# A change to a kernel

A Trainium2 kernel in raw Bass. Each change is traced through the code before it is run; then its result is given, and at the end why.

## The inputs

The reference program's inputs, by name, type and shape:

~~~text
L0_attn_x: float32 [1, 2048, 128]
L0_attn_ln_gamma: float32 [128]
L0_attn_ln_beta: float32 [128]
L0_attn_w_qkv: float32 [128, 384]
L0_attn_b_qkv: float32 [384]
L0_attn_w_out: float32 [128, 128]
L0_attn_b_out: float32 [128]
L0_ffn_ln1_g: float32 [128]
L0_ffn_ln1_b: float32 [128]
L0_ffn_ln2_g: float32 [128]
L0_ffn_ln2_b: float32 [128]
L0_ffn_Wq: float32 [128, 128]
L0_ffn_bq: float32 [128]
L0_ffn_Wk: float32 [128, 128]
L0_ffn_bk: float32 [128]
L0_ffn_Wv: float32 [128, 128]
L0_ffn_bv: float32 [128]
L0_ffn_Wo: float32 [128, 128]
L0_ffn_bo: float32 [128]
L0_ffn_Wr: float32 [128, 8]
L0_ffn_br: float32 [8]
L0_ffn_e_w1: float32 [8, 128, 512]
L0_ffn_e_b1: float32 [8, 512]
L0_ffn_e_w2: float32 [8, 512, 128]
L0_ffn_e_b2: float32 [8, 128]
L1_attn_W_in: float32 [128, 256]
L1_attn_conv_w: float32 [256, 1, 4]
L1_attn_conv_b: float32 [256]
L1_attn_W_x: float32 [256, 40]
L1_attn_W_dt: float32 [8, 256]
L1_attn_b_dt: float32 [256]
L1_attn_A_log: float32 [256, 16]
L1_attn_D: float32 [256]
L1_attn_W_out: float32 [256, 128]
L1_ffn_weight: float32 [128, 128]
L1_ffn_alpha: float32 [1]
L1_ffn_bias: float32 [128]
L2_attn_Wq: float32 [128, 128]
L2_attn_bq: float32 [128]
L2_attn_Wk: float32 [128, 128]
L2_attn_bk: float32 [128]
L2_attn_Wv: float32 [128, 128]
L2_attn_bv: float32 [128]
L2_attn_Wo: float32 [128, 128]
L2_attn_bo: float32 [128]
L2_attn_orf: float32 [32, 8]
L2_ffn_rW1: float32 [64, 128]
L2_ffn_rb1: float32 [64]
L2_ffn_ln_g: float32 [64]
L2_ffn_ln_b: float32 [64]
L2_ffn_rW2: float32 [8, 64]
L2_ffn_rb2: float32 [8]
L2_ffn_qW: float32 [8, 128, 128]
L2_ffn_qb: float32 [8, 128]
L2_ffn_kW: float32 [8, 128, 128]
L2_ffn_kb: float32 [8, 128]
L2_ffn_vW: float32 [8, 128, 128]
L2_ffn_vb: float32 [8, 128]
L2_ffn_oW: float32 [8, 128, 128]
L2_ffn_ob: float32 [8, 128]
L3_attn_conv_w: float32 [4, 1, 128]
L3_attn_conv_b: float32 [128]
L3_attn_Wp: float32 [128, 128]
L3_attn_bp: float32 [128]
L3_attn_Ws: float32 [128, 64]
L3_attn_bs: float32 [64]
L3_attn_A_log: float32 [64]
L3_attn_dt_log: float32 [64]
L3_attn_Wo: float32 [64, 128]
L3_attn_bo: float32 [128]
L3_ffn_W_router: float32 [128, 4]
L3_ffn_W1: float32 [4, 128, 512]
L3_ffn_b1: float32 [4, 512]
L3_ffn_Wo: float32 [512, 128]
L3_ffn_bo: float32 [128]
L3_ffn_ln_gamma: float32 [128]
L3_ffn_ln_beta: float32 [128]
~~~

## The kernel

This version passes the check below. Parts that the changes do not touch are left out, as marked.

~~~python
import concourse.bass as bass
from concourse import mybir
from contextlib import ExitStack
import numpy as np
F32 = mybir.dt.float32
BF16 = mybir.dt.bfloat16
ALU = mybir.AluOpType
ACT = mybir.ActivationFunctionType
X = mybir.AxisListType.X
P = 128
T = 2048
NT = T // P
NC = T // 512
H = 16
HD = P // H
NPAIR = H // 2
PARTS_Q = (2, 1, 0, 0, 0, 1)
NR = len(PARTS_Q)
ROWS_OF_Q = (slice(2, 5), slice(1, 6, 4), slice(0, 1))
ROWS_OF_K = (slice(0, 3), slice(4, 6), slice(3, 4))
ROWS = NR * HD
SCALE = HD ** -0.5
MASKED = -1e30
class Chain:
    def __init__(self, eng, sem):
        self.eng, self.sem, self.n = eng, sem, 0
    def __call__(self, ins):
        self.n += 1
        ins.then_inc(self.sem, 1)
        self.eng.wait_ge(self.sem, self.n)
# ... lines 31 to 49 left out
    def sem(self, name):
        s = self.nc.alloc_semaphore(name=f"{self.layer}{name}")
        self.sems.append(s)
        return s
# ... lines 54 to 61 left out
def head_order(v):
    return v.rearrange("c (p j d) -> c j d p", p=NPAIR, j=2)
def split_heads(v):
    return v.rearrange("c (j d p) -> c j d p", p=NPAIR, j=2)
def pair_order(v):
    return v.rearrange("c (p j d) -> c j p d", p=NPAIR, j=2)
def split_pairs(v):
    return v.rearrange("c (j p d) -> c j p d", p=NPAIR, j=2)
def pair_column(v):
    return v.rearrange("(p j d a) -> j p d a", p=NPAIR, j=2, a=1)
# ... lines 72 to 125 left out
                                        pattern=[[-1, P]], channel_multiplier=1).then_inc(zeroed, 1)
            pool.wait_ge(zeroed, 4)
class Attention:
    def __init__(self, c, ctx):
        sb, nc = c.sb, c.nc
        self.hi = sb(ctx, "part_hi", [P, T], BF16)
        self.mid = sb(ctx, "part_mid", [P, T], BF16)
        self.lo = sb(ctx, "part_lo", [P, T], BF16)
        self.kx = sb(ctx, "k_parts", [P, 2, NPAIR, T], BF16)
        self.v = sb(ctx, "v_and_ones", [P, 2, NT, H, HD + 1], F32)
        self.q = sb(ctx, "q_parts", [P, 3, NPAIR, P], BF16)
        self.prob = c.qk[:, :, :].rearrange("p a (b j k q) -> p (a b) j k q", b=2, j=2, k=2)
        self.mx = sb(ctx, "chunk_max", [P, H, NC], F32)
        self.negm = sb(ctx, "minus_max", [P, H], F32)
        self.rest = sb(ctx, "minus_max_rest", [P, 4, 4], F32)
        self.mparts = sb(ctx, "minus_max_parts", [P, 4, 2, 3, 2], BF16)
        self.mrow = sb(ctx, "minus_max_rows", [12, 4, P], BF16)
        self.oTs = sb(ctx, "out_channels", [P, 512], F32)
        self.out = sb(ctx, "out_and_denominators", [P, H, HD + 1], F32)
        self.rden = sb(ctx, "denominators", [P, H], F32)
        self.start = sb(ctx, "start_credit", [P, 7], F32)
        self.one = sb(ctx, "one", [P, 1], F32)
        self.ones = sb(ctx, "ones_rows", [3, T], BF16)
        self.wp = sb(ctx, "w_head_order", [P, 2, P], F32)
        self.q_dram = nc.dram_tensor(f"{c.layer}q_rows_dram", [2, NPAIR, HD, NR, T], BF16, kind="Internal").ap()
        self.k_rows_dram = nc.dram_tensor(f"{c.layer}k_rows_dram", [2, NPAIR, HD, NR, T], BF16, kind="Internal").ap()
        self.k_dram = nc.dram_tensor(f"{c.layer}k_parts_dram", [8, 2, NPAIR, HD, NR, T], BF16, kind="Internal").ap()
class AttentionConstants:
    FILLS = 3
    def __init__(self, c, at, buffers):
        self.c, self.at, self.buffers = c, at, buffers
        self.filled, self.ones_set = c.sem("attn_filled"), c.sem("attn_ones_set")
    def gpsimd(self):
        g, at = self.c.nc.gpsimd, self.at
        g.memset(at.ones[:, :], 1.0).then_inc(self.filled, 1)
        g.memset(at.v[:, :, :, :, :], 1.0).then_inc(self.filled, 1)
        g.memset(at.one[:, :], 1.0).then_inc(self.filled, 1)
    def wait(self, eng):
        eng.wait_ge(self.filled, self.FILLS)
    def sync(self, sp):
        self.wait(sp)
        at = self.at
        ones = at.ones[:, :].unsqueeze(1).to_broadcast([3, NPAIR, T])
        for k in range(self.buffers):
            for j in range(2):
                sp.dma_start(at.kx[64 * j + ROWS:64 * j + ROWS + 3, k, :, :], ones).then_inc(self.ones_set, 16)
    def sync_end(self, sp):
        sp.wait_ge(self.ones_set, 16 * 2 * self.buffers)
def store_rows(eng, dram, part, rows, stored):
    n = len(range(NR)[rows])
    for j in range(2):
# ... lines 177 to 184 stand in the diff
        n = len(range(NR)[ROWS_OF_K[which]])
        for j in range(2):
            eng.dma_start(at.k_dram[bass.ds(e, 1), j, :, :, ROWS_OF_K[which], :].rearrange("e p d n t -> (e p d) n t"),
                          part[64 * j:64 * j + 64, :].unsqueeze(1).to_broadcast([64, n, T])).then_inc(parts_stored, 16)
def load_keys(c, at, eng, buf, e, g, k_loaded):
    pairs = slice(2 * g, 2 * g + 2)
    for j in range(2):
        eng.dma_start(at.kx[64 * j:64 * j + ROWS, buf, pairs, :],
                      at.k_dram[bass.ds(e, 1), j, pairs].rearrange("e p d r t -> (e p) (d r) t").rearrange("p r t -> r p t")).then_inc(k_loaded, 16)
class Span:
    def __init__(self, causal):
        self.causal = causal
    def key_tiles(self, tile, u):
        return [kt for kt in (2 * u, 2 * u + 1) if not self.causal or kt <= tile]
    def steps(self, tile):
        return tile // 2 + 1 if self.causal else NT // 2
    def chunks(self, tile):
        return tile // 4 + 1 if self.causal else NC
    def width(self, tile, chunk):
        return P * (tile % 4 + 1) if self.causal and chunk == tile // 4 else 512
    def step_base(self, tile):
        return sum(4 * self.steps(i) for i in range(tile)) if self.causal else tile * (2 * NT)
    def max_base(self, tile):
        return sum(NPAIR * self.chunks(i) for i in range(tile)) if self.causal else tile * (NPAIR * NC)
class Ring:
    BANK0, BANKS = 4, 3
    def __init__(self, span, lead, tiles, routed):
        self.span, self.lead, self.late = span, lead, 2 if span.causal else 1
        self.tiles, self.routed = tiles, routed
        self.orders = [self.fills(i) for i in range(tiles + 1)]
        self.base = [self.BANKS if routed else 0]
        for order in self.orders:
            self.base.append(self.base[-1] + len(order))
        self.size = len(self.orders[1])
        assert not routed or self.base[1] == self.size and self.size % self.BANKS == 0
    def rows_in(self, g):
        ahead, group = divmod(g + self.lead - self.late, 4)
        return group, ahead
    def due(self, i, s):
        steps = self.span.steps(i)
        g, u = s // steps, s % steps
        names = []
        if u == min(2, steps - 1):
            group, ahead = self.rows_in(g)
            if self.routed or i + ahead < self.tiles:
                names.append(f"rows{group}")
        if i > 0 and s == min(4, 4 * steps - 2):
            names.append("out")
        if self.routed and s == 12:
            names.append("q")
        if self.routed and i > 0 and s in (14, 20):
            names.append("outT" if s == 14 else "proj")
        return names
    def fills(self, i):
        if i == self.tiles:
            return [(0, 0), (0, 1), "out", "outT", "proj"] if self.routed else ["out"]
        steps = 4 * self.span.steps(i)
        order = [(0, 0), (0, 1)]
        for s in range(steps):
            if s + 1 < steps:
                order += [(s + 1, 0), (s + 1, 1)]
            order += self.due(i, s)
        return order
    def place(self, i, name):
        return self.orders[i].index(name)
    def number(self, i, n):
        return self.base[i] + n if isinstance(i, int) else i * self.size + n
    def bank(self, i, n):
        return self.BANK0 + (self.base[i] + n if isinstance(i, int) else n) % self.BANKS
    def free_when(self, i, n):
        return self.number(i, n + 1)
    def read_when(self, i, n):
# ... lines 257 to 263 stand in the diff
    span = Span(tri is not None)
    ring = Ring(span, lead, tiles, routed is not None)
    SLOTS = 3
    oT = c.ps[:, 7, :]
    def first_pass_of(i, g):
        ahead, group = divmod(g + lead, G)
        return group, i + ahead
    def exists(tile):
        return routed is not None or tile < tiles
    def each_tile(eng, body):
        if not routed:
            for i in range(tiles):
                body(i)
            return tiles
        for i in range(2 * routed.least_rounds):
            body(i)
        rounds = eng.value_load(routed.rounds[0:1, 0:1], min_val=routed.least_rounds, max_val=tiles // 2)
        for r in range(routed.least_rounds, tiles // 2):
            with eng.If(rounds > r):
                body(2 * r)
                body(2 * r + 1)
        return rounds * 2
    def kx(tile):
        return at.kx[:, tile % 2 if routed else 0]
    def vx(tile):
        return at.v[:, tile % 2 if routed else 0]
    q_loaded = [c.sem(f"attn_q_loaded{k}") for k in range(2)]
    max_loaded = [c.sem(f"attn_max_loaded{g}") for g in range(G)]
    s1_ready, s1_read = c.sem("attn_s1_ready"), c.sem("attn_s1_read")
    s2_ready, s2_read, pv_done = c.sem("attn_s2_ready"), c.sem("attn_s2_read"), c.sem("attn_pv_done")
    negm_ready, mparts_ready = c.sem("attn_negm_ready"), c.sem("attn_mparts_ready")
    first_rows_turned, first_rows_copied = c.sem("attn_first_rows_turned"), c.sem("attn_first_rows_copied")
    oT_copied, oT_filled = c.sem("attn_oT_copied"), c.sem("attn_oT_filled")
    pool_chain, rden_ready, heads_ready = c.sem("attn_pool_chain"), c.sem("attn_rden_ready"), c.sem("attn_heads_ready")
    if routed:
        k_loaded = [[c.sem(f"attn_k_loaded{k}{g}") for g in range(G)] for k in range(2)]
        v_loaded = [c.sem(f"attn_v_loaded{k}") for k in range(2)]
        last_y_stored = c.sem("attn_last_y_stored")
        first_q_turned, first_q_copied = c.sem("attn_first_q_turned"), c.sem("attn_first_q_copied")
        qparts_ready, w_out_loaded, y_stored = c.sem("attn_qparts_ready"), c.sem("attn_w_out_loaded"), c.sem("attn_y_stored")
    QL = 16 * (2 * NR if routed else 2)
    KL = 16 * 2
    ML = 16 * 2
    VL = 16 * 2
    with nc.Block() as block:
        @block.sync
        def _(sp):
            def load_q(tile):
                slot, loaded = tile % SLOTS, q_loaded[tile % 2]
                if routed:
                    sp.wait_ge(qparts_ready, tile + 1)
                    for j in range(2):
                        for r, which in enumerate(PARTS_Q):
                            sp.dma_start(at.q[64 * j + r:64 * j + ROWS:NR, slot, :, :],
                                         routed.qparts[64 * j:64 * j + 64, which, :]).then_inc(loaded, 16)
                else:
                    for j in range(2):
                        sp.dma_start(at.q[64 * j:64 * j + ROWS, slot, :, :],
                                     at.q_dram[j].rearrange("p d r t -> (d r) p t")[:, :, tile * P:(tile + 1) * P]).then_inc(loaded, 16)
            def load_max(g, tile):
                for j in range(2):
                    sp.dma_start(at.q[64 * j + ROWS:64 * j + ROWS + 3, tile % SLOTS, 2 * g:2 * g + 2, :],
# ... lines 326 to 375 left out
            for g in range(lead - ring.late):
# ... lines 377 to 397 left out
        def _(pool):
# ... lines 399 to 404 left out
                    ins.then_inc(pool_chain, 1)
                    pool.wait_ge(pool_chain, self.k)
            def same(dst, src):
                ones = at.one[:, :] if len(src.shape) == 2 else at.one[:, :].unsqueeze(2)
                return g_.tensor_tensor(dst, src, ones.to_broadcast(list(src.shape)), ALU.mult)
            def split(src, parts, rest, link, ready):
                link(same(parts[0], src))
                link(g_.tensor_tensor(rest, src, parts[0], ALU.subtract))
                link(same(parts[1], rest))
                g_.tensor_tensor(parts[2], rest, parts[1], ALU.subtract).then_inc(ready, 1)
            link = Link()
            def split_max(g, tile):
                pool.wait_ge(negm_ready, tile * G + (g + 1))
                split(at.negm[:, 4 * g:4 * g + 4].rearrange("p (a j) -> p j a", j=2), [at.mparts[:, g, :, n, :] for n in range(3)],
                      at.rest[:, g, :].rearrange("p (j a) -> p j a", j=2), link, mparts_ready)
            def split_q():
                split(routed.qT[:, :], [routed.qparts[:, n, :] for n in range(3)], routed.qrest[:, :], link, qparts_ready)
            if routed:
                for k in range(2):
                    if k:
                        pool.wait_ge(q_loaded[0], QL)
                    pool.wait_ge(first_q_copied, k + 1)
                    split_q()
            for g in range(lead):
                split_max(g, 0)
            def whole_tile(i):
                if routed:
                    routed.load_index(pool, i + 2, i % 2)
                for g in range(G):
                    group, tile = first_pass_of(i, g)
                    if routed and g == 0:
                        pool.wait_ge(routed.list_loaded, i * 16 + 48)
                        routed.gather(pool, i % 2)
                    if routed and g == 2:
                        pool.wait_ge(q_loaded[(i + 1) % 2], ((i + 1) // 2 + 1) * QL)
                        pool.wait_ge(s2_read, ring.read_when(i, ring.place(i, "q")))
                        split_q()
                    if exists(tile):
                        split_max(group, tile)
            done = each_tile(pool, whole_tile)
            if routed:
                for k in range(2):
                    pool.wait_ge(routed.gathered[k], done * 8 + 16)
        @block.tensor
        def _(pe):
            def first_pass(g, unit, tile):
                chunks = span.chunks(tile)
                pp, chunk = unit // chunks, unit % chunks
                if unit == 0:
                    if g == 0:
# ... lines 455 to 460 stand in the diff
                diagonal = tri is not None and chunk == chunks - 1
                pe.wait_ge(s1_read, span.max_base(tile) + (n + 1))
                for j in range(2):
                    last = nc.tensor.matmul(c.ps[:, 2 * (n % 2) + j, 0:width], at.q[64 * j:64 * j + ROWS, tile % SLOTS, pair, :],
                                            kx(tile)[64 * j:64 * j + ROWS, pair, chunk * 512:chunk * 512 + width],
                                            start=True, stop=not diagonal)
                if diagonal:
                    for j in range(2):
                        last = nc.tensor.matmul(c.ps[:, 2 * (n % 2) + j, width - P:width], c.identb[:, :], tri.query[:, :], start=False, stop=True)
                last.then_inc(s1_ready, 1)
            def second_pass(s, i):
                steps = span.steps(i)
                g, u = s // steps, s % steps
                if u == 0:
                    pe.wait_ge(max_loaded[g], i * ML + ML)
                kts = span.key_tiles(i, u)
                diagonal = tri is not None and i in kts
                bank = []
                for j in range(2):
                    n = ring.place(i, (s, j))
                    pe.wait_ge(s2_read, ring.free_when(i, n))
                    bank.append(ring.bank(i, n))
                for kk, kt in enumerate(kts):
                    for pp in range(2):
                        pair = 2 * g + pp
                        opening, closing = kk == 0 and pp == 0, kt == kts[-1] and pp == 1
                        for j in range(2):
                            last = nc.tensor.matmul(c.ps[:, bank[j], (2 * kk + pp) * P:(2 * kk + pp + 1) * P],
                                                    kx(i)[64 * j:64 * j + ROWS + 3, pair, kt * P:(kt + 1) * P],
                                                    at.q[64 * j:64 * j + ROWS + 3, i % SLOTS, pair, :],
                                                    start=opening or not diagonal, stop=not diagonal)
                            if closing and not diagonal:
                                last.then_inc(s2_ready, 1)
                if diagonal:
                    kk = len(kts) - 1
                    for j in range(2):
                        nc.tensor.matmul(c.ps[:, bank[j], 2 * kk * P:(2 * kk + 2) * P], c.identb[:, :],
                                         tri.key[:, :].unsqueeze(1).to_broadcast([P, 2, P]), start=False, stop=True).then_inc(s2_ready, 1)
            def weighted_values(s, i):
                steps = span.steps(i)
                g, u = s // steps, s % steps
                kts = span.key_tiles(i, u)
                for kk, kt in enumerate(kts):
                    for pp in range(2):
                        for j in range(2):
                            m = 2 * pp + j
                            last = nc.tensor.matmul(oT[32 * m:32 * m + HD + 1, g * P:(g + 1) * P], vx(i)[:, kt, 4 * g + m, :],
                                                    at.prob[:, s % 4, j, kk, pp * P:(pp + 1) * P], start=kt == 0, stop=u == steps - 1 and kt == kts[-1])
                last.then_inc(pv_done, 1)
            def turn_rows(g, bank):
# ... lines 511 to 527 left out
            def side_work(i, g, name):
# ... lines 529 to 531 left out
                elif name == "outT":
                    turn_heads(i, n)
                elif name == "proj":
                    project(i, n, ring.place(i, "outT"))
                elif name == "q":
# ... lines 537 to 577 left out
            for g in range(lead):
                for unit in range(2 * span.chunks(0)):
                    first_pass(g, unit, 0)
                if g > 0 and g - 1 < lead - ring.late:
# ... lines 582 to 585 left out
            pe.wait_ge(first_rows_copied, lead - ring.late)
# ... lines 587 to 600 left out
        def _(act):
# ... lines 602 to 611 left out
            def empty(name, i, n):
# ... lines 613 to 617 left out
                elif name == "outT":
                    nc.scalar.activation(routed.outT[:, :], bank[:, 0:P], ACT.Copy).then_inc(s2_read, 1)
                elif name == "proj":
                    act.wait_ge(y_stored, i * 16)
                    nc.scalar.activation(routed.y[:, :], bank[:, 0:P], ACT.Copy).then_inc(s2_read, 1)
                elif name == "q":
# ... lines 624 to 641 left out
            for g in range(lead - ring.late):
# ... lines 643 to 654 left out
        def _(dve):
# ... lines 656 to 668 left out
                dve.wait_ge(s2_read, ring.read_when(i, n))
                v.reciprocal(at.rden[:, :], at.out[:, :, HD]).then_inc(rden_ready, 1)
                dve.wait_ge(rden_ready, i)
                dst = c.heads[:, 0:1, :] if routed else c.heads[:, i:i + 1, :]
                v.tensor_tensor(dst.rearrange("p a (h d) -> p (a h) d", d=HD), at.out[:, :, 0:HD],
                                at.rden[:, :].unsqueeze(2).to_broadcast([P, H, HD]), ALU.mult).then_inc(heads_ready, 1)
            def whole_tile(i):
                for g in range(G):
                    group, tile = first_pass_of(i, g)
                    units = range(2 * span.chunks(tile)) if exists(tile) else []
                    for unit in units[:4]:
                        maximum(group, unit, tile)
                    if tri is None and g == 1 and i > 0:
                        divided(i, ring.place(i, "out"))
                    for unit in units[4:]:
                        maximum(group, unit, tile)
                    if exists(tile):
                        finish_max(group, tile)
                if tri is not None and i > 0:
                    divided(i, ring.place(i, "out"))
            v.memset(oT, 1.0).then_inc(oT_filled, 1)
            v.memset(at.start[:, 0:1], 0.0).then_inc(s1_read, 2)
            v.memset(at.start[:, 1:2], 0.0).then_inc(s2_read, ring.BANKS + ring.base[0])
            v.memset(at.start[:, 2:3], 0.0).then_inc(pv_done, 4)
            v.memset(at.start[:, 3:4], 0.0).then_inc(heads_ready, 1)
            v.memset(at.start[:, 4:5], 0.0).then_inc(oT_copied, 1)
            if routed:
                v.memset(at.start[:, 5:6], 0.0).then_inc(y_stored, 16)
                v.memset(at.start[:, 6:7], 0.0).then_inc(s2_ready, ring.base[0])
            for g in range(lead):
                for unit in range(2 * span.chunks(0)):
                    maximum(g, unit, 0)
                finish_max(g, 0)
            done = each_tile(dve, whole_tile)
            divided(done, ring.place(tiles, "out"))
            if not routed:
                dve.wait_ge(heads_ready, tiles + 1)
def l0_attention(c, at, ins, fixed):
    nc = c.nc
    c.layer = "l0a_"
    with ExitStack() as ctx:
        w = c.sb(ctx, "w_qkv", [P, 3 * P], F32)
        w_out = c.sb(ctx, "w_out", [P, P], F32)
        gamma, beta = c.sb(ctx, "gamma", [P, 1], F32), c.sb(ctx, "beta", [P, 1], F32)
        bq, bk = c.sb(ctx, "b_q", [P, 1], F32), c.sb(ctx, "b_k", [P, 1], F32)
        bv, b_out = c.sb(ctx, "b_v", [P, P], F32), c.sb(ctx, "b_out", [P, P], F32)
        b_qkv = ins["L0_attn_b_qkv"]
        pairs = [(w[:, :], ins["L0_attn_w_qkv"]), (w_out[:, :], ins["L0_attn_w_out"]),
                 (gamma[:, :], column(ins["L0_attn_ln_gamma"])), (beta[:, :], column(ins["L0_attn_ln_beta"])),
                 (bv[:, :], row_view(b_qkv[2 * P:3 * P], P)), (b_out[:, :], row_view(ins["L0_attn_b_out"], P))]
# ... lines 719 to 727 stand in the diff
    w_loaded, var_ready, std_ready, chain = c.sem("w_loaded"), c.sem("var_ready"), c.sem("std_ready"), c.sem("chain")
    w_ordered = c.sem("w_ordered")
    n_ready, h_ready, hT_psum, hT_ready = c.sem("n_ready"), c.sem("h_ready"), c.sem("hT_psum"), c.sem("hT_ready")
# ... lines 731 to 737 stand in the diff
    parts = ((at.hi[:, :], at.mid[:, :], at.lo[:, :]),
             (free(c.a[:, 0:NT // 2, :]), free(c.a[:, NT // 2:, :]), at.q[:, 0:2, :, :].rearrange("p k a q -> p (k a q)")))
    rest = (c.kT, c.qT)
    banks = (4, 0)
    with nc.Block() as block:
        @block.sync
        def _(sp):
            for dst, src in loads:
                sp.dma_start(dst, src, allow_slow_non_contiguous=True).then_inc(w_loaded, 16)
            if fixed:
                fixed.sync(sp)
            part_ready = ([(hi_ready[m], NC) for m in range(2)], [(mid_ready[m], 1) for m in range(2)], [(lo_ready[m], 1) for m in range(2)])
            for which in range(3):
                sp.wait_ge(*part_ready[which][0])
# ... lines 752 to 761 stand in the diff
            @block.gpsimd
            def _(pool):
                fixed.gpsimd()
                fixed.wait(pool)
        @block.vector
        def _(dve):
            v = nc.vector
            link = Chain(dve, chain)
            layer_norm_vector(c, dve, link, c.x, c.n, var_ready, std_ready, 1, norms[0][0], n_ready)
            dve.wait_ge(n_ready, NC)
            layer_norm_vector(c, dve, link, c.n, c.a, var_ready, std_ready, 2, norms[1][0], h_ready)
            dve.wait_ge(w_loaded, 16 * len(loads))
            v.tensor_copy(split_pairs(at.wp[:, 1, :]), pair_order(wk)).then_inc(w_ordered, 1)
            v.tensor_copy(split_pairs(at.wp[:, 0, :]), pair_order(wq)).then_inc(w_ordered, 1)
            for m, bias in enumerate((bk, bq)):
                for b in range(NC):
                    dve.wait_ge(hi_ready[m], b + 1)
                    chunk = slice(b * 512, (b + 1) * 512)
                    v.scalar_tensor_tensor(rest[m][:, chunk], ps[:, banks[m] + b, :], bias[:, :], parts[m][0][:, chunk],
                                           ALU.add, ALU.subtract).then_inc(rest_ready[m], 1)
            for m in range(2):
                dve.wait_ge(mid_ready[m], 1)
                v.tensor_tensor(parts[m][2], rest[m], parts[m][1], ALU.subtract).then_inc(lo_ready[m], 1)
            if fixed:
                fixed.wait(dve)
            for b in range(4):
                dve.wait_ge(v_psum, b + 1)
                v.tensor_tensor(at.v[:, 0, 4 * b:4 * b + 4, :, 0:HD], ps[:, 4 + b, :].rearrange("p (t h d) -> p t h d", t=4, h=H),
                                bv[:, :].rearrange("p (h d) -> p h d", h=H).unsqueeze(1).to_broadcast([P, 4, H, HD]),
                                ALU.add).then_inc(v_ready, 1)
            dve.wait_ge(v_ready, 4)
        @block.tensor
        def _(pe):
            transpose_tokens(c, pe, c.a, 0, hT_psum, h_ready)
            pe.wait_ge(w_ordered, 2)
            pe.wait_ge(hT_ready, NC)
            project_channels(c, at.wp[:, 1, :], c.nT, 4, k_psum)
            project_channels(c, at.wp[:, 0, :], c.nT, 0, q_psum)
            pe.wait_ge(rest_ready[0], NC)
            project_tokens(c, c.nT, wv, 4, v_psum)
        @block.scalar
        def _(act):
            layer_norm_scalar(c, act, var_ready, std_ready, 1)
            layer_norm_scalar(c, act, var_ready, std_ready, 2)
            act.wait_ge(w_loaded, 16 * len(loads))
            _, gamma, beta = norms[1]
            evacuate(c, act, 0, c.nT, hT_psum, 0, hT_ready, beta[:, :], gamma[:, :])
            for m, psum, bias in ((0, k_psum, bk), (1, q_psum, bq)):
                evacuate(c, act, banks[m], parts[m][0], psum, 0, hi_ready[m], bias[:, :])
# ... lines 811 to 816 stand in the diff
    with nc.Block() as block:
        @block.tensor
        def _(pe):
            transpose_tokens(c, pe, c.a, 0, aT_psum)
            pe.wait_ge(aT_ready, NC)
            project_tokens(c, c.nT, w_out[:, :], 4, y_psum)
        @block.scalar
        def _(act):
            evacuate(c, act, 0, c.nT, aT_psum, 0, aT_ready)
        @block.vector
        def _(dve):
            link = Chain(dve, chain)
            link(nc.vector.tensor_tensor(into[:, :, :], into[:, :, :], b_out[:, :].unsqueeze(1).to_broadcast([P, NT, P]), ALU.add))
            add_banks(c, dve, link, into, 4, y_psum)
            if then_into_x:
                link(nc.vector.tensor_tensor(c.x[:, :, :], c.x[:, :, :], into[:, :, :], ALU.add))
def add_banks(c, dve, link, into, bank0, ready):
    for b in range(4):
        sl = slice(4 * b, 4 * b + 4)
        dve.wait_ge(ready, b + 1)
        link(c.nc.vector.tensor_tensor(into[:, sl, :], into[:, sl, :], c.ps[:, bank0 + b, :].rearrange("p (t d) -> p t d", t=4), ALU.add))
class DiagonalMask:
    def __init__(self, c, ctx):
        self.query = c.sb(ctx, "mask_by_query", [P, P], BF16)
        self.key = c.sb(ctx, "mask_by_key", [P, P], BF16)
        nc = c.nc
        drawn = c.sem("mask_drawn")
        with nc.Block() as block:
            @block.gpsimd
            def _(pool):
                nc.gpsimd.memset(self.query[:, :], 0.0).then_inc(drawn, 1)
                nc.gpsimd.memset(self.key[:, :], 0.0).then_inc(drawn, 1)
                pool.wait_ge(drawn, 2)
                nc.gpsimd.affine_select(out=self.query[:, :], in_=self.query[:, :], compare_op=ALU.is_ge, fill=MASKED,
                                        base=0, pattern=[[-1, P]], channel_multiplier=1).then_inc(drawn, 1)
                nc.gpsimd.affine_select(out=self.key[:, :], in_=self.key[:, :], compare_op=ALU.is_ge, fill=MASKED,
                                        base=0, pattern=[[1, P]], channel_multiplier=-1).then_inc(drawn, 1)
                pool.wait_ge(drawn, 4)
def l0_ffn(c, at, ins):
    nc = c.nc
    c.layer = "l0f_"
    E = 8
    with ExitStack() as ctx:
        w_out, b_out = c.sb(ctx, "w_out", [P, P], F32), c.sb(ctx, "b_out", [P, P], F32)
        with ExitStack() as actx:
            w = c.sb(actx, "w_qkv", [P, 3, P], F32)
            gamma, beta = c.sb(actx, "gamma", [P, 1], F32), c.sb(actx, "beta", [P, 1], F32)
            bq, bk, bv = c.sb(actx, "b_q", [P, 1], F32), c.sb(actx, "b_k", [P, 1], F32), c.sb(actx, "b_v", [P, P], F32)
            loads = [(w[:, k, :], ins[f"L0_ffn_W{m}"]) for k, m in enumerate("qkv")]
            loads += [(w_out[:, :], ins["L0_ffn_Wo"]), (gamma[:, :], column(ins["L0_ffn_ln1_g"])),
                      (beta[:, :], column(ins["L0_ffn_ln1_b"])), (bv[:, :], row_view(ins["L0_ffn_bv"], P)),
                      (b_out[:, :], row_view(ins["L0_ffn_bo"], P))]
# ... lines 869 to 876 stand in the diff
        l0_router(c, ctx, ins, E, mix, bias)
        experts(c, ctx, E, ins["L0_ffn_e_w1"], lambda e: ins["L0_ffn_e_w2"][bass.ds(e, 1)], bias, mix)
        add_to_residual(c)
def top_choice(c, v, link, logits, best, tie, order, choice, width):
    def wide(s):
        return s.unsqueeze(2).to_broadcast([P, NT, width])
    link(v.tensor_reduce(best, logits, X, ALU.max))
    link(v.tensor_tensor(choice, logits, wide(best), ALU.is_equal))
    link(v.tensor_tensor(choice, choice, order.unsqueeze(1).to_broadcast([P, NT, width]), ALU.mult))
    link(v.tensor_reduce(tie, choice, X, ALU.max))
    link(v.tensor_tensor(choice, choice, wide(tie), ALU.is_equal))
def draw_order(c, pool, order, width, drawn):
    for e in range(width):
        c.nc.gpsimd.memset(order[:, e:e + 1], float(width - e)).then_inc(drawn, 1)
def l0_router(c, ctx, ins, E, mix, bias):
    nc = c.nc
    ps = c.ps
    with ExitStack() as rctx:
        gamma, beta = c.sb(rctx, "gamma2", [P, 1], F32), c.sb(rctx, "beta2", [P, 1], F32)
        wr, br = c.sb(rctx, "w_router", [P, E], F32), c.sb(rctx, "b_router", [P, E], F32)
        b1, b2 = c.sb(rctx, "b1_rows", [E * 4, P], F32), c.sb(rctx, "b2_rows", [E, P], F32)
        lg, ch, ex = (c.sb(rctx, n, [P, NT, E], F32) for n in ("logits", "choice", "rest"))
        best, second, tie = (c.sb(rctx, n, [P, NT], F32) for n in ("best", "second", "tie"))
        order = c.sb(rctx, "order", [P, E], F32)
        mixT = c.sb(rctx, "mix_rows", [E, T], F32)
        w_loaded, var_ready, std_ready, chain = c.sem("r_w_loaded"), c.sem("r_var_ready"), c.sem("r_std_ready"), c.sem("r_chain")
        h_ready, hT_psum, hT_ready, drawn = c.sem("r_h_ready"), c.sem("r_hT_psum"), c.sem("r_hT_ready"), c.sem("r_order_drawn")
        b1_psum, b1_ready, lg_psum, shifted, exp_ready = (c.sem("r_" + n) for n in ("b1_psum", "b1_ready", "lg_psum", "shifted", "exp_ready"))
        mix_ready, mixT_psum, mixT_ready, b2_psum = (c.sem("r_" + n) for n in ("mix_ready", "mixT_psum", "mixT_ready", "b2_psum"))
        loads = [(gamma[:, :], column(ins["L0_ffn_ln2_g"])), (beta[:, :], column(ins["L0_ffn_ln2_b"])),
                 (wr[:, :], ins["L0_ffn_Wr"]), (br[:, :], row_view(ins["L0_ffn_br"], E)),
                 (b1[:, :], ins["L0_ffn_e_b1"].rearrange("e (f p) -> (e f) p", p=P)), (b2[:, :], ins["L0_ffn_e_b2"])]
        with nc.Block() as block:
            @block.sync
            def _(sp):
                for dst, src in loads:
                    sp.dma_start(dst, src).then_inc(w_loaded, 16)
            @block.gpsimd
            def _(pool):
                draw_order(c, pool, order, E, drawn)
            @block.tensor
            def _(pe):
                transpose_tokens(c, pe, c.a, 0, hT_psum, h_ready)
                pe.wait_ge(w_loaded, 16 * len(loads))
                nc.tensor.transpose(ps[:, 4, 0:E * 4], b1[:, :], c.ident[0:E * 4, 0:E * 4]).then_inc(b1_psum, 1)
                pe.wait_ge(hT_ready, NC)
                for t in range(NT):
                    last = nc.tensor.matmul(ps[:, 5, t * E:(t + 1) * E], c.nT[:, t * P:(t + 1) * P], wr[:, :], start=True, stop=True)
                last.then_inc(lg_psum, 1)
                pe.wait_ge(mix_ready, 1)
# ... lines 927 to 937 left out
            def _(act):
                layer_norm_scalar(c, act, var_ready, std_ready, 1)
                act.wait_ge(w_loaded, 16 * len(loads))
                evacuate(c, act, 0, c.nT, hT_psum, 0, hT_ready, beta[:, :], gamma[:, :])
# ... lines 942 to 1210 left out
class BroadcastRows:
# ... lines 1212 to 1219 left out
    def load(self, eng, k, n):
        for row, dst in zip((n, n + self.n_states), self.buffers[k]):
            eng.dma_start(dst, self.dram[bass.ds(row, 1), :].to_broadcast([P, T])).then_inc(self.loaded[k], 16)
# ... lines 1223 to 1321 left out
        loads = [(w[:, :], ins["L1_ffn_weight"]), (alpha[:, :], row_view(ins["L1_ffn_alpha"], 1)), (bias[:, :], row_view(ins["L1_ffn_bias"], P))]
# ... lines 1323 to 1358 left out
def l2_performer(c, ins):
# ... lines 1360 to 1364 left out
    with ExitStack() as ctx:
        b_out, woT = c.sb(ctx, "b_out", [P, P], F32), c.sb(ctx, "woT", [P, P], F32)
        with ExitStack() as fctx:
            w, wT = c.sb(fctx, "w", [P, 4, P], F32), c.sb(fctx, "wT", [P, 3, P], F32)
            bq, bk, bv = c.sb(fctx, "b_q", [P, 1], F32), c.sb(fctx, "b_k", [P, 1], F32), c.sb(fctx, "b_v", [P, P], F32)
# ... lines 1370 to 1384 left out
            loads += [(bq[:, :], column(ins["L2_attn_bq"])), (bk[:, :], column(ins["L2_attn_bk"])),
                      (bv[:, :], row_view(ins["L2_attn_bv"], P)), (b_out[:, :], row_view(ins["L2_attn_bo"], P)), (orf[:, :], ins["L2_attn_orf"])]
            with nc.Block() as block:
# ... lines 1388 to 1477 left out
                def _(act):
                    norm.scalar(act, c.nT)
                    act.wait_ge(w_loaded, 16 * len(loads))
                    evacuate(c, act, 4, c.kT, k_psum, 0, k_ready, bk[:, :])
                    evacuate(c, act, 0, c.qT, q_psum, 0, q_ready, bq[:, :])
# ... lines 1483 to 1491 left out
                def _(dve):
# ... lines 1493 to 1508 left out
                    for b in range(4):
                        dve.wait_ge(v_psum, b + 1)
                        v.tensor_tensor(v1[:, 4 * b:4 * b + 4, :, 0:HD], ps[:, 4 + b, :].rearrange("p (t h d) -> p t h d", t=4, h=H),
                                        bv[:, :].rearrange("p (h d) -> p h d", h=H).unsqueeze(1).to_broadcast([P, 4, H, HD]), ALU.add).then_inc(v_ready, 1)
# ... lines 1513 to 1577 left out
def l2_ffn(c, at, ins, fixed):
    c.layer = "l2f_"
    E, K = 8, 2
    with ExitStack() as ctx:
# ... lines 1582 to 1586 left out
        l2_router(c, ins, rt, E, K, gate, slot, row, y_row, fixed)
        l2_prepare(c, at, ins, rt, slot, row)
        attention_loop(c, at, 3, routed=rt)
        l2_collect(c, rt, gate, y_row)
def l2_router(c, ins, rt, E, K, gate, slot, row, y_row, fixed):
    nc, ps = c.nc, c.ps
    W = P // 2
    with ExitStack() as ctx:
# ... lines 1595 to 1605 left out
        before, ones = c.sb(ctx, "before", [P, P], F32), c.sb(ctx, "ones", [P, P], F32)
# ... lines 1607 to 1619 left out
        loads = [(w1[:, :], ins["L2_ffn_rW1"]), (w2[:, :], ins["L2_ffn_rW2"]), (ob[:, :], ins["L2_ffn_ob"]),
                 (b1[:, :], row_view(ins["L2_ffn_rb1"], W)), (g1[:, :], column(ins["L2_ffn_ln_g"])),
                 (g0[:, :], column(ins["L2_ffn_ln_b"])), (b2[:, :], row_view(ins["L2_ffn_rb2"], E))]
# ... lines 1623 to 1627 left out
        with nc.Block() as block:
            @block.sync
            def _(sp):
                for dst, src in loads:
                    sp.dma_start(dst, src).then_inc(w_loaded, 16)
                fixed.sync(sp)
                fixed.sync_end(sp)
            @block.gpsimd
            def _(pool):
# ... lines 1637 to 1644 left out
                fixed.gpsimd()
                fixed.wait(pool)
# ... lines 1647 to 1783 left out
def l2_prepare(c, at, ins, rt, slot, row):
    nc, ps = c.nc, c.ps
    E, K = rt.E, 2
    with ExitStack() as ctx:
        w = c.sb(ctx, "w_qkvo", [P, 2, 4, P], F32)
        bq, bv, bk = c.sb(ctx, "b_q", [P, 2, P], F32), c.sb(ctx, "b_v", [P, 2, P], F32), c.sb(ctx, "b_k", [P, 2], F32)
# ... lines 1790 to 1796 left out
        (wT_psum, wT_ready, k_psum, hi_ready, v_psum, v_ready, q_psum, q_ready, rest_ready, mid_ready, parts_ready, ordered,
         v_stored, q_stored, blanked, scattered) = (c.sem("p_" + n) for n in (
             "wT_psum", "wT_ready", "k_psum", "hi_ready", "v_psum", "v_ready", "q_psum", "q_ready", "rest_ready", "mid_ready", "parts_ready",
             "ordered", "v_stored", "q_stored", "blanked", "scattered"))
# ... lines 1801 to 1804 left out
        with nc.Block() as block:
            def done(n, e):
                return e * n + n
            def each_expert(eng, body):
                with eng.Fori(0, E // 2) as r:
# ... lines 1810 to 1812 left out
            def _(sp):
# ... lines 1814 to 1816 left out
                def load_biases(k, e):
                    def vector(name):
                        return ins[name][bass.ds(e, 1)]
                    sp.dma_start(bq[:, k, :], vector("L2_ffn_qb").to_broadcast([P, P])).then_inc(b_loaded[k], 16)
                    sp.dma_start(bv[:, k, :], vector("L2_ffn_vb").to_broadcast([P, P])).then_inc(b_loaded[k], 16)
                    for j in range(2):
                        sp.dma_start(bk[64 * j:64 * j + 64, k:k + 1], vector("L2_ffn_kb").rearrange("e (p j d) -> j p d e", p=NPAIR, j=2)[j],
                                     allow_slow_non_contiguous=True).then_inc(b_loaded[k], 16)
                def stores(e, k, r):
# ... lines 1826 to 1832 left out
                    sp.dma_start(rt.q_dram[bass.ds(e * T, T), :].rearrange("(t p) d -> p t d", p=P), c.a).then_inc(q_stored, 16)
# ... lines 1834 to 1842 left out
                for s in (v_stored, q_stored):
# ... lines 1844 to 1848 left out
            def _(pool):
# ... lines 1850 to 1866 left out
                pool.wait_ge(q_stored, done(16, E))
# ... lines 1868 to 1898 left out
            def _(act):
# ... lines 1900 to 1904 left out
                def keys(e, k, r):
                    act.wait_ge(parts_stored[k], done(96, r))
                    act.wait_ge(b_loaded[k], r * LOADS + LOADS)
                    for n in range(NC):
                        act.wait_ge(k_psum, e * 4 + (n + 1))
                        nc.scalar.activation(parts[k][0][:, n * 512:(n + 1) * 512], ps[:, n, :], ACT.Identity, bias=bk[:, k:k + 1]).then_inc(hi_ready, 1)
# ... lines 1911 to 1918 left out
            def _(dve):
                v = nc.vector
                for n, (s, credit) in enumerate(((parts_ready, 1), (q_psum, 4), (q_ready, 4), (v_ready, 2), (parts_stored[0], 96), (parts_stored[1], 96),
                                                 (v_stored, 16), (q_stored, 16), (o_stored[1], 16))):
                    v.memset(start[:, n:n + 1], 0.0).then_inc(s, credit)
                def biases(e, k, r):
                    dve.wait_ge(b_loaded[k], r * LOADS + LOADS)
                    dve.wait_ge(q_ready, done(4, e))
                    v.tensor_copy(split_heads(bq_ordered[:, :]), head_order(bq[:, k, :])).then_inc(ordered, 1)
                    dve.wait_ge(parts_ready, done(1, e))
                    for b in range(NC):
                        dve.wait_ge(hi_ready, e * 4 + (b + 1))
                        chunk = slice(b * 512, (b + 1) * 512)
                        v.scalar_tensor_tensor(rest[:, chunk], ps[:, b, :], bk[:, k:k + 1], parts[k][0][:, chunk],
                                               ALU.add, ALU.subtract).then_inc(rest_ready, 1)
                    dve.wait_ge(v_stored, done(16, e))
                    for half in range(2):
                        dve.wait_ge(v_psum, e * 2 + (half + 1))
                        v.tensor_tensor(at.v[:, 0, 8 * half:8 * half + 8, :, 0:HD], ps[:, 4:6, :].rearrange("p b (t h d) -> p (b t) h d", t=4, h=H),
                                        bv[:, k, :].rearrange("p (h d) -> p h d", h=H).unsqueeze(1).to_broadcast([P, 8, H, HD]),
                                        ALU.add).then_inc(v_ready, 1)
                    dve.wait_ge(ordered, e + 1)
                    dve.wait_ge(q_stored, done(16, e))
# ... lines 1942 to 1984 left out
        loads = [(conv_w[:, :], ins["L3_attn_conv_w"].rearrange("k a d -> d (k a)")), (conv_b[:, :], column(ins["L3_attn_conv_b"])),
                 (wp[:, :], ins["L3_attn_Wp"]), (bp[:, :], ins["L3_attn_bp"].rearrange("(k n) -> n k", n=N)), (ws[:, :], ins["L3_attn_Ws"]),
                 (bs[:, :], column(ins["L3_attn_bs"])), (log[:, 0:1], column(ins["L3_attn_A_log"])), (log[:, 1:2], column(ins["L3_attn_dt_log"])),
                 (w_out[:, :], ins["L3_attn_Wo"]), (b_out[:, :], row_view(ins["L3_attn_bo"], P))]
# ... lines 1989 to 2053 left out
def l3_ffn(c, ins, out):
# ... lines 2055 to 2060 left out
    with ExitStack() as ctx:
        gamma, beta, b_out = (c.sb(ctx, n, [P, P], F32) for n in ("gamma", "beta", "b_out"))
# ... lines 2063 to 2073 left out
        loads = [(wr[:, :], ins["L3_ffn_W_router"]), (b_out[:, :], row_view(ins["L3_ffn_bo"], P)),
                 (gamma[:, :], row_view(ins["L3_ffn_ln_gamma"], P)), (beta[:, :], row_view(ins["L3_ffn_ln_beta"], P))]
# ... lines 2076 to 2139 left out
        with nc.Block() as block:
# ... lines 2141 to 2197 left out
            def _(dve):
# ... lines 2199 to 2206 left out
                def finish(k):
# ... lines 2208 to 2218 left out
                    for t in tiles:
                        last = v.scalar_tensor_tensor(c.a[:, t, :], c.n[:, t, :], c.mean_var[:, t, 0:1], gamma[:, :], ALU.subtract, ALU.mult)
# ... lines 2221 to 2227 left out
                link(v.tensor_tensor(c.x[:, :, :], c.x[:, :, :], beta[:, :].unsqueeze(1).to_broadcast([P, NT, P]), ALU.add))
# ... lines 2229 to 2232 left out
def build(nc, ins, out):
    with ExitStack() as ctx:
        c = Core(nc, ctx)
        constants(c, ins)
        with ExitStack() as actx:
            at = Attention(c, actx)
# ... lines 2239 to 2248 left out
        with ExitStack() as actx:
            c.layer = "l2f_"
            at = Attention(c, actx)
# ... lines 2252 to 2286 left out
~~~

## The check

Each version is built for the chip and then run in the instruction-level simulator with its race detector on. The run must end, and the outputs must be finite and agree with the reference within bounds. A version can fail by a data race, a semaphore race, a deadlock, NaN or inf, wrong values, a read of memory that it has not written, or a refusal by the build. The simulator fills memory that was never written with NaN and refuses most reads of bytes that still belong to an earlier tile. The race detector takes semaphore waits and drains, with what follows from them, as order. Queue order serves between TensorE's matmuls and transposes, except in the row-tile case below; on another engine it does not order a compute instruction's write after an earlier compute instruction's read, whatever the distance. It also counts as data races, when nothing orders them, two engines on one PSUM bank and 32-partition quadrant, reads included; two matmuls from different row tiles of one tiling mode into one bank and quadrant; and two Pool instructions in which different Q7 cores both read or both write the same 16 partitions, the cores being counted from each operand's start partition. A wait on an engine's compute instruction covers its earlier compute instructions. Most reads of SBUF or PSUM bytes last written under another tensor's name are refused, padding included.

## Change 1, to the kernel above

~~~diff
--- before.py
+++ after.py
@@ -177,8 +177,9 @@
         eng.dma_start(dram[j, :, :, rows, :].rearrange("p d n t -> (p d) n t"),
                       part[64 * j:64 * j + 64, :].unsqueeze(1).to_broadcast([64, n, T])).then_inc(stored, 16)
 def place_keys(at, eng, keys_placed):
-    for j in range(2):
-        eng.dma_start(at.kx[64 * j:64 * j + ROWS, 0, :, :], at.k_rows_dram[j].rearrange("p d r t -> (d r) p t")).then_inc(keys_placed, 16)
+    for pair in range(NPAIR):
+        for j in range(2):
+            eng.dma_start(at.kx[64 * j:64 * j + ROWS, 0, pair, :], at.k_rows_dram[j, pair].rearrange("d r t -> (d r) t")).then_inc(keys_placed[pair // 2], 16)
 def store_keys(at, eng, e, parts, parts_ready, count, parts_stored):
     eng.wait_ge(parts_ready, count)
     for which, part in enumerate(parts):
@@ -257,7 +258,7 @@
         return self.number(i, n + 1 + self.BANKS)
 def share(n, u, steps):
     return range(u * n // steps, (u + 1) * n // steps)
-def attention_loop(c, at, lead, tri=None, routed=None):
+def attention_loop(c, at, lead, tri=None, routed=None, keys_placed=None):
     nc = c.nc
     G = 4
     tiles = routed.tiles if routed else NT
@@ -455,6 +456,8 @@
                         pe.wait_ge(q_loaded[tile % 2], (tile // 2 + 1) * QL)
                     if routed:
                         pe.wait_ge(k_loaded[tile % 2][g], (tile // 2 + 1) * KL)
+                    elif tile == 0:
+                        pe.wait_ge(keys_placed[g], 16 * 2 * 2)
                 pair = 2 * g + pp
                 n = g * 2 * chunks + unit
                 width = span.width(tile, chunk)
@@ -719,9 +722,9 @@
         for j in range(2):
             pairs.append((bq[64 * j:64 * j + 64, :], pair_column(b_qkv[0:P])[j]))
             pairs.append((bk[64 * j:64 * j + 64, :], pair_column(b_qkv[P:2 * P])[j]))
-        attention_layer(c, at, pairs, [(1e-5, None, None), (1e-5, gamma, beta)],
-                        w[:, 0:P], w[:, P:2 * P], w[:, 2 * P:3 * P], bq, bk, bv, fixed)
-        attention_loop(c, at, 3)
+        keys_placed = attention_layer(c, at, pairs, [(1e-5, None, None), (1e-5, gamma, beta)],
+                                      w[:, 0:P], w[:, P:2 * P], w[:, 2 * P:3 * P], bq, bk, bv, fixed)
+        attention_loop(c, at, 3, keys_placed=keys_placed)
         attention_out(c, w_out, b_out, c.n, then_into_x=True)
 def attention_layer(c, at, loads, norms, wq, wk, wv, bq, bk, bv, fixed):
     nc = c.nc
@@ -731,7 +734,7 @@
     q_psum, k_psum, v_psum = c.sem("q_psum"), c.sem("k_psum"), c.sem("v_psum")
     v_ready = c.sem("v_ready")
     hi_ready, rest_ready, mid_ready, lo_ready = ([c.sem(f"{n}_ready{m}") for m in "kq"] for n in ("hi", "rest", "mid", "lo"))
-    k_stored, q_stored, keys_placed = c.sem("k_stored"), c.sem("q_stored"), c.sem("keys_placed")
+    k_stored, q_stored, keys_placed = c.sem("k_stored"), c.sem("q_stored"), [c.sem(f"keys_placed{g}") for g in range(NPAIR // 2)]
     ps = c.ps
     def free(v):
         return v.rearrange("p t d -> p (t d)").bitcast(BF16)
@@ -752,10 +755,7 @@
                 store_rows(sp, at.k_rows_dram, parts[0][which], ROWS_OF_K[which], k_stored)
                 sp.wait_ge(*part_ready[which][1])
                 store_rows(sp, at.q_dram, parts[1][which], ROWS_OF_Q[which], q_stored)
-            sp.wait_ge(k_stored, 16 * 2 * 3)
-            place_keys(at, sp, keys_placed)
             sp.wait_ge(q_stored, 16 * 2 * 3)
-            sp.wait_ge(keys_placed, 16 * 2)
             if fixed:
                 fixed.sync_end(sp)
         if fixed:
@@ -811,6 +811,9 @@
             for m in range(2):
                 act.wait_ge(rest_ready[m], NC)
                 nc.scalar.activation(parts[m][1], rest[m], ACT.Copy).then_inc(mid_ready[m], 1)
+            act.wait_ge(k_stored, 16 * 2 * 3)
+            place_keys(at, act, keys_placed)
+    return keys_placed
 def attention_out(c, w_out, b_out, into, then_into_x):
     nc = c.nc
     aT_psum, aT_ready, y_psum, chain = c.sem("aT_psum"), c.sem("aT_ready"), c.sem("y_psum"), c.sem("out_chain")
@@ -869,8 +872,8 @@
             for j in range(2):
                 loads.append((bq[64 * j:64 * j + 64, :], pair_column(ins["L0_ffn_bq"])[j]))
                 loads.append((bk[64 * j:64 * j + 64, :], pair_column(ins["L0_ffn_bk"])[j]))
-            attention_layer(c, at, loads, [(1e-5, None, None), (1e-5, gamma, beta)], w[:, 0, :], w[:, 1, :], w[:, 2, :], bq, bk, bv, None)
-            attention_loop(c, at, 4, tri=DiagonalMask(c, actx))
+            keys_placed = attention_layer(c, at, loads, [(1e-5, None, None), (1e-5, gamma, beta)], w[:, 0, :], w[:, 1, :], w[:, 2, :], bq, bk, bv, None)
+            attention_loop(c, at, 4, tri=DiagonalMask(c, actx), keys_placed=keys_placed)
         attention_out(c, w_out, b_out, c.n, then_into_x=False)
         mix = c.sb(ctx, "expert_weights", [P, NT, E], F32)
         bias = c.sb(ctx, "b1_columns", [P, E * 4], F32)
~~~

### Trace

1. The hunks in order.
 - `place_keys`: 2 DMAs become 16, one per (pair, j), into `at.kx[64j:64j+48, 0, pair, :]`. They increment `keys_placed[pair // 2]`.
 - `attention_loop`: new parameter `keys_placed=None`.
 - `first_pass`: on PE, a wait `keys_placed[g] >= 64` at unit 0 of tile 0 when not routed.
 - `l0_attention`: receives the list and passes it on.
 - `attention_layer`: one semaphore becomes four.
 - SP: loses the wait on `k_stored`, the call to `place_keys` and the wait on `keys_placed`.
 - ACT: gains the `k_stored` wait and the call at its end, and the list is returned.
 - `l0_ffn`: same plumbing with `lead` 4 and a mask.

2. Shapes. `k_rows_dram` is [2, 8, 8, 6, 2048], so `[j, pair]` is [8, 6, 2048], and `"d r t -> (d r) t"` gives [48, 2048]. The strides are 6·2048 for d and 2048 for r, so they merge. The destination has `ROWS` = 6·8 = 48 partitions and 2048 columns. For pair 0, j 0 the rows are 0..47; for pair 7, j 1 they are 64..111. The old form sent `(d r) p t` to the same rows for all pairs. Row d·6+r of each pair is unchanged, so the data and placement are the same.

3. Counts. Pairs 0,1 go to index 0, pairs 2,3 to 1, pairs 4,5 to 2, pairs 6,7 to 3. Each index receives 2 pairs × 2 halves = 4 DMAs × 16 = 64. The list has `NPAIR // 2` = 4 entries. The wait is `16 * 2 * 2` = 64, which is the full total. The Trainium skill's DMA page warns that a partial count on a shared semaphore proves nothing; here only the complete sum satisfies the wait, so all four transfers of the group have landed.

4. Does every group meet its wait before its first read? With `lead` = 3 the prologue runs `first_pass(g, 0, 0)` for g = 0, 1, 2. Group 3 of tile 0 comes from `first_pass_of(0, 0)`: divmod(3, 4) = (0, 3), thus group 3, tile 0, whose unit 0 waits on index 3. `first_pass_of(0, 1)` is group 0, tile 1, and needs no new wait because index 0 was met earlier on PE. With `lead` = 4 all four groups run in the prologue. Units 0..7 of a group use `pair = 2 * g + pp`, so unit 0's wait covers both pairs and all key columns.

5. Could the second pass read group 3's keys early? It opens with `pe.wait_ge(max_loaded[g], i * ML + ML)`. For g = 3, tile 0 those rows come from the maximum of group 3, which needs `s1_ready` from its first pass, issued after the `keys_placed[3]` wait on PE. The left-out placement lines inside `whole_tile` do not alter this dependence. Rows 48..50 and 112..114 that it also reads are the ones, filled by `fixed.sync` and still awaited by `fixed.sync_end(sp)`; the new DMAs stop at row 47 or 111.

6. Do the key DMAs read complete DRAM rows? `store_rows` runs for three parts with two DMAs each, all on `k_stored`: 6·16 = 96, and ACT waits for `16 * 2 * 3` = 96. ROWS_OF_K covers rows {0,1,2}, {4,5}, {3}, all six. The wait now sits on the issuing engine, as the Trainium skill's DMA page requires for a DMA that reads what another wrote. Closed.

7. Can ACT deadlock there? SP's sequence is hi k, hi q, mid k, mid q, lo k, lo q. It needs `hi_ready` and `mid_ready` for both m, which ACT issues before its new wait, and `lo_ready`, which DVE produces after `mid_ready`. DVE's `rest_ready` needs only the hi evacuations. PE's V projection needs `rest_ready[0]` and the DVE drains it. Nothing before `k_stored` = 96 waits on ACT's later instructions. SP no longer waits for keys at all. No cycle.

8. The removed SP waits: what else did they protect? `k_stored` protected `at.hi`, `at.mid`, `at.lo` against rewriting; ACT now holds that completion before the block ends. `q_stored` remains on SP, and it protects `at.q[:, 0:2]`, which holds the low part of q, before `load_q` overwrites it. `keys_placed` protected `kx` and `k_rows_dram`, whose readers and later writers are next.

9. Key DMAs in flight past the block. Their reader is PE, covered in steps 4 and 5. Other activity in the loop: SP reads `q_dram`, ACT writes `at.prob` in `c.qk`, Pool touches `negm`, `rest`, `mparts`. None names `kx` buffer 0 or `k_rows_dram`. `DiagonalMask` fills its own fresh tensors while `at.kx` is live. Closed.

10. Reuse by `l0_ffn`: its `store_rows` rewrites `k_rows_dram` and its `place_keys` rewrites `kx`. By then PE in layer 0 has waited on all four indexes and its matmuls ended in a closed block; `attention_out` and its blocks follow. So write after read in DRAM and write after write in `kx` are both ordered through PE and the block ends.

11. Are the semaphores fresh? `c.sem` prefixes `c.layer`, `l0a_` or `l0f_`, so the names differ. There are three more per layer, six at most, against the 256 on the core, of which some are reserved. How `self.sems` is cleared is left out; the printed uses finish inside the layer. In the routed call `keys_placed` is None, and the `elif` is not reached since `if routed` takes the branch.

12. Engine legality: a plain bf16 copy from DRAM to SBUF issued on ACT is HWDGE, which the Trainium skill's DMA page allows. Contiguous rows of 4 KiB over 48 partitions give few descriptors. The SBUF side takes partitions only from dim 0.

13. Weighing: no fault was met. The riskiest access is PE's read of `kx` for group 3, tile 0, with `lead` 3, while the DMAs cross a block boundary; `pe.wait_ge(keys_placed[g], 16 * 2 * 2)` closes it. Residual doubt is in the left-out semaphore release. The forecast is a pass.

Verdict before the run: it passes the check (chance of passing: 88 in 100).

### Result

The version passed the check. It also gave the right result on a Trainium2 chip.

## Why change 1 passed

A near version failed with a semaphore race:

~~~text
SemaphoreRace: PE (I-1134) waits for semaphore $127 l0a_keys_placed >= 64, which can be met by Activation (I-350) (incremented it to 16), Activation (I-351) (incremented it to 32), Activation (I-352) (incremented it to 48), Activation (I-353) (incremented it to 64) and also by Activation (I-362) (incremented it to 208), Activation (I-363) (incremented it to 224), Activation (I-364) (incremented it to 240), Activation (I-365) (incremented it to 256): on hardware the wait may pass after either.
~~~

From that version to this one:

~~~diff
--- before.py
+++ after.py
@@ -180,5 +180,5 @@
     for pair in range(NPAIR):
         for j in range(2):
-            eng.dma_start(at.kx[64 * j:64 * j + ROWS, 0, pair, :], at.k_rows_dram[j, pair].rearrange("d r t -> (d r) t")).then_inc(keys_placed, 16)
+            eng.dma_start(at.kx[64 * j:64 * j + ROWS, 0, pair, :], at.k_rows_dram[j, pair].rearrange("d r t -> (d r) t")).then_inc(keys_placed[pair // 2], 16)
 def store_keys(at, eng, e, parts, parts_ready, count, parts_stored):
     eng.wait_ge(parts_ready, count)
@@ -458,5 +458,5 @@
                         pe.wait_ge(k_loaded[tile % 2][g], (tile // 2 + 1) * KL)
                     elif tile == 0:
-                        pe.wait_ge(keys_placed, (g + 1) * 16 * 2 * 2)
+                        pe.wait_ge(keys_placed[g], 16 * 2 * 2)
                 pair = 2 * g + pp
                 n = g * 2 * chunks + unit
@@ -735,5 +735,5 @@
     v_ready = c.sem("v_ready")
     hi_ready, rest_ready, mid_ready, lo_ready = ([c.sem(f"{n}_ready{m}") for m in "kq"] for n in ("hi", "rest", "mid", "lo"))
-    k_stored, q_stored, keys_placed = c.sem("k_stored"), c.sem("q_stored"), c.sem("keys_placed")
+    k_stored, q_stored, keys_placed = c.sem("k_stored"), c.sem("q_stored"), [c.sem(f"keys_placed{g}") for g in range(NPAIR // 2)]
     ps = c.ps
     def free(v):
~~~

The easiest place to break was PE's wait for the keys of one group, now that the 16 DMAs leave ACT unawaited and land in the loop. `pe.wait_ge(keys_placed[g], 16 * 2 * 2)` holds because `.then_inc(keys_placed[pair // 2], 16)` gives each group its own semaphore: 2 pairs × 2 halves × 16 = 64, and nothing else increments it. The value 64 is therefore reachable only when all four DMAs of that group have landed.

The near version used one `keys_placed` for all 16 DMAs, 256 in total, and waited for `(g + 1) * 16 * 2 * 2`. Its message names PE's wait for 64 as met by I-350 to I-353, the first group's four DMAs, and also by I-362 to I-365, the last group's four. The completions of DMAs in flight are not FIFO, so 64 could come in part from increments of later groups while rows of pairs 0 and 1 are still missing. The Trainium skill's DMA page states the rule: completion is not FIFO per issuing engine, and two DMAs in flight on one semaphore can fill each other's count. ACT's wait for `k_stored` at 96 still keeps the DRAM rows complete before the key loads start.

The trace in hindsight. The forecast was right. Step 3 decided it: four DMAs per index, 64 each, waited for in full; step 4 placed that wait before each group's first read. Steps 6 and 7 closed the DRAM read and the deadlock.

Step 8 is borne out by `parts`: k uses `at.hi`, `at.mid`, `at.lo`, and q uses the two halves of `c.a` and `at.q[:, 0:2, :, :]`.



Steps 9 and 10 leaned partly on left-out loop lines, and step 11 left the semaphore release open; the pass settles these for the simulator, and the chip run gave the right result.

To carry over. When DMAs are split so that a consumer starts on the first group, check that each group's wait counts a semaphore only that group increments, or one whose other increments are each ordered after the wait or after the increments it counts, and that it asks for the group's full total.
